# A change to a kernel

A Trainium2 kernel in raw Bass. Each change is traced through the code before it is run; then its result is given, and at the end why.

## The inputs

From the reference program:

~~~python
kernel_name = 'mk_xattn_ffn_d2_seqx_r4_824b05'
~~~

The reference program's inputs, by name, type and shape:

~~~text
x: float32 [16, 100, 256]
ctx_1024: float32 [16, 361, 256]
L0_xattn_Wq: float32 [256, 256]
L0_xattn_bq: float32 [256]
L0_xattn_Wk: float32 [256, 256]
L0_xattn_bk: float32 [256]
L0_xattn_Wv: float32 [256, 256]
L0_xattn_bv: float32 [256]
L0_xattn_Wo: float32 [256, 256]
L0_xattn_bo: float32 [256]
L0_ffn_gate_w: float32 [8, 256]
L0_ffn_expert_bias: float32 [8]
L0_ffn_w_up: float32 [8, 352, 256]
L0_ffn_w_down: float32 [8, 256, 352]
L0_ffn_shared_w_up: float32 [352, 256]
L0_ffn_shared_w_down: float32 [256, 352]
L1_xattn_W_q: float32 [256, 256]
L1_xattn_W_k: float32 [256, 256]
L1_xattn_W_v: float32 [256, 256]
L1_xattn_W_o: float32 [256, 256]
L1_ffn_weight: float32 [256, 256]
L1_ffn_bias: float32 [256]
~~~

## The kernel

This version passes the check below. Parts that the changes do not touch are left out, as marked.

~~~python
import concourse.bass as bass
from concourse import mybir
from contextlib import ExitStack
F32 = mybir.dt.float32
BF16 = mybir.dt.bfloat16
I32 = mybir.dt.int32
ALU = mybir.AluOpType
ACT = mybir.ActivationFunctionType
AX = mybir.AxisListType
BATCH, TOK, KEYS, DM = 16, 100, 361, 256
NH, HD = 16, 16
P = 128
KC = DM // P
HPC = P // HD
ROWS = NH * TOK
NT = -(-ROWS // P)
LAST_ROWS = ROWS - (NT - 1) * P
NG = -(-NT // 2)
KCH = [(c * P, min(P, KEYS - c * P)) for c in range(-(-KEYS // P))]
NKC = len(KCH)
KPAD = NKC * P
# ... lines 22 to 28 left out
NGR = NH // HPG
# ... lines 30 to 41 left out
BLK = 32
NB = DM // BLK
FP6_MAX = 7.5
ROUND_TO_GRID = 1.5 * 2.0 ** 20
GONE = -1.0e30
PICKED = 1.0e30
TICKS = 4 * NG
CG = 32
PER_Q = P // CG
SECOND = 4
# ... lines 52 to 56 left out
        self.off, self.par = off, off % 2
    def n(self, per_batch, more=0):
        return self.off * per_batch + more
class Step:
    def __init__(self, off):
        self.off = off
    def batch(self, lag):
# ... lines 64 to 83 stand in the diff
    def wait_full(self, eng, step, use):
        wait(eng, self.full, self.before(step, use) + 1)
    def wait_read(self, eng, step, use):
        wait(eng, self.free, self.before(step, use) + 1)
def attention_ffn_kernel(nc, a, out):
    with ExitStack() as ctx:
        def sb(name, shape, dt=F32):
            return ctx.enter_context(nc.sbuf_tensor(name, shape, dt))
        def sem(name):
            return ctx.enter_context(nc.semaphore(name))
# ... lines 94 to 99 left out
        ident = sb("ident_sb", [P, P])
# ... lines 101 to 103 left out
        minus_half = sb("minus_half", [P, 1])
# ... lines 105 to 113 left out
        mv = sb("mv", [TOK, 4, 2])
        rstd = sb("rstd", [TOK, 4])
        XN = [sb(f"XN{n}", [TOK, DM]) for n in range(4)]
# ... lines 117 to 130 left out
        WT = [sb(f"WT{n}", [P, KPAD]) for n in range(2)]
        E1 = [sb(f"E1_{n}", [P, KPAD]) for n in range(2)]
# ... lines 133 to 135 left out
        PT0, PT1 = sb("PT0", [P, NKC, ROWS]), sb("PT1", [P, NKC, ROWS])
# ... lines 137 to 142 left out
        X3 = sb("X3", [TOK, DM])
# ... lines 144 to 155 left out
        qs = sb("qs", [P, 3, 2 * NB])
        QW = [sb(f"QW{n}", [TOK, DM]) for n in range(4)]
        def pb(name):
            return ctx.enter_context(nc.psum_tensor(name, [P, 512], F32))
        S0 = [pb("S0a"), pb("S0b")]
        S1 = pb("S1")
        TB = pb("TB")
# ... lines 163 to 165 left out
        PA, PB = pb("PA"), pb("PB")
        early_loaded, wv0_loaded, late_loaded = sem("early_loaded"), sem("wv0_loaded"), sem("late_loaded")
        zeroed = sem("zeroed")
        x_loaded, ctx_loaded, ctx1_loaded, stored = sem("x_loaded"), sem("ctx_loaded"), sem("ctx1_loaded"), sem("stored")
        moe_staged, moe_cast = sem("moe_staged"), sem("moe_cast")
        wff_loaded, wff_scaled, wff_rounded, wff_binade = sem("wff_loaded"), sem("wff_scaled"), sem("wff_rounded"), sem("wff_binade")
        wff_y, wff_full, wff_ready = sem("wff_y"), sem("wff_full"), sem("wff_ready")
        dve_chain, gp_chain = sem("dve_chain"), sem("gp_chain")
        sp_settled = sem("sp_settled")
        pe_settled, dve_settled, gp_settled = sem("pe_settled"), sem("dve_settled"), sem("gp_settled")
        s0_full, v1_ready, s0_read, nb0_ready = sem("s0_full"), sem("v1_ready"), sem("s0_read"), sem("nb0_ready")
        r_ready, e0_ready, er_ready, w0_ready = sem("r_ready"), sem("e0_ready"), sem("er_ready"), sem("w0_ready")
        s1_full, nb1_ready, e1_ready = sem("s1_full"), sem("nb1_ready"), sem("e1_ready")
        c0_full, c1_full, cx0_ready, cx1_ready = sem("c0_full"), sem("c1_full"), sem("cx0_ready"), sem("cx1_ready")
        c_cleared = sem("c_cleared")
# ... lines 181 to 186 stand in the diff
        gates_ready = sem("gates_ready")
        xe0_ready, xe1_ready, hs_ready, h_ready = sem("xe0_ready"), sem("xe1_ready"), sem("hs_ready"), sem("h_ready")
        scale_ready, y_ready, binade_ready, xd_ready, x4_ready = sem("scale_ready"), sem("y_ready"), sem("binade_ready"), sem("xd_ready"), sem("x4_ready")
        LAST_AT = 2
        def pt0_of(k):
# ... lines 192 to 221 stand in the diff
        def rows_of(t):
            return LAST_ROWS if t == NT - 1 else P
        def quads_of(t):
            done = lambda u: (ROWS if u == NT - 1 else (u + 1) * P) // (PER_Q * TOK)
# ... lines 226 to 231 stand in the diff
            return NR - 1 if t == NT - 1 else t % (NR - 1)
        def r_of(t):
            return R[turn(t)]
# ... lines 235 to 241 stand in the diff
            return (b.par + t // 2) % 2 * 2 + t % 2
        EARLY_SP = [("wk0", W["wk0"]), ("ident", ident)]
        EARLY_ACT = [("wq0", W["wq0"]), ("bk0", bk0), ("groupmask", groupmask), ("bq0", bq0)]
        N_EARLY = len(EARLY_SP) + len(EARLY_ACT)
        LATE = [("wo0", W["wo0"]), ("wq1", W["wq1"]), ("wk1", W["wk1"]), ("wv1", W["wv1"]),
# ... lines 247 to 261 left out
        def on_grid(eng, link, linked, marks, bufs, n, cols, ready, ops):
            y, two_e, w, o = (x[:, :] for x in bufs)
            tt, ts = eng.tensor_tensor, eng.tensor_scalar
            for op in ops:
                if op:
                    linked(marks["grid"])
                if op == 0:
                    ins = ts(w, two_e, ROUND_TO_GRID, 1.0, ALU.mult, ALU.mult)
                if op == 1:
                    ins = tt(o, y, w, ALU.add)
                if op == 2:
                    ins = tt(o, o, w, ALU.subtract)
                if op == 3:
                    ins = tt(w, o, y, ALU.subtract)
                if op == 4:
                    ins = ts(two_e, two_e, 1.0 / 16, 1.0, ALU.mult, ALU.mult)
                if op == 5:
                    ins = tt(w, w, two_e, ALU.subtract)
                if op == 6:
                    ins = ts(w, w, 0.0, 2.0, ALU.is_ge, ALU.mult)
                if op == 7:
                    ins = tt(w, w, two_e, ALU.mult)
                if op == 8:
                    ins = tt(o, o, w, ALU.subtract)
                if op == 9:
                    scale = qs[0:n, 1, 0:cols // BLK].unsqueeze(2).to_broadcast([n, cols // BLK, BLK])
                    o3 = o.rearrange("p (b k) -> p b k", k=BLK)
                    tt(o3, o3, scale, ALU.mult).then_inc(ready, 1)
                else:
                    marks["grid"] = link(ins)
        block = ctx.enter_context(nc.Block())
        @block.sync
        def _(sp):
            def load(dst, name, s):
                src = a[name]
                if dst.shape[0] == P and len(dst.shape) == 3:
                    src = src.rearrange("(c p) n -> p c n", p=P)
# ... lines 299 to 301 left out
            def step(st):
                first = st.off
# ... lines 304 to 327 left out
                if first == 0:
                    for part in range(MOE_STAGES):
# ... lines 330 to 335 left out
                        else:
                            src = a["w_down"][es]
# ... lines 338 to 366 left out
        def _(pe):
# ... lines 368 to 387 left out
            def scores0(b, tiles):
                for t in tiles:
                    if t in (0, HALF):
                        pe.wait_ge(qb0_ready, b.n(KC, 2 if t else 1))
                    wait(pe, e0_ready, b.n(NT, t - 1))
                    wait(pe, s0_read, b.n(NT, t - 1))
                for t in tiles:
                    ps, K = S0[alt(b, t)], K0[b.par]
                    if t == NT - 1:
                        for c in range(KC):
                            last = mm(ps[0:LAST_ROWS, 0:KEYS], QL0[:, c, :], K[:, c, :], start=(c == 0), stop=(c == KC - 1))
                    else:
                        g, piece = place_of(t)
# ... lines 401 to 412 stand in the diff
                    for c, (_, kn) in enumerate(KCH):
                        for j, h in enumerate(heads[q]):
                            last = mm(C[j * CG:j * CG + VW, q * TOK:(q + 1) * TOK], V[b.par][0:kn, c, h, :],
                                      PT[0:kn, c, h * TOK:(h + 1) * TOK], start=(c == 0), stop=(c == NKC - 1))
                if t == NT - 1:
                    last.then_inc(full, 1)
# ... lines 419 to 423 left out
            def transposed(bank, ps, st, use, src, n=TOK):
                bank.wait_free(pe, st, use)
                for c in range(KC):
                    last = nc.tensor.transpose(ps[:, c * TOK:(c + 1) * TOK], src[:, c * P:(c + 1) * P], ident[0:n, 0:n])
                last.then_inc(bank.full, 1)
            def keys(bank, ps, st, use, w, m, cx):
                bank.wait_free(pe, st, use)
                return project(lambda c: cx[:, c, :], lambda c: W[w][:, c, m * P:(m + 1) * P], ps[:, 0:KEYS])
            def values(bank, ps, st, use, w, c, cx):
                bank.wait_free(pe, st, use)
                k0, kn = KCH[c]
                return project(lambda k: W[w][:, k, :], lambda k: cx[:, k, k0:k0 + kn], ps[0:kn, 0:DM])
            def transposes0(st, k):
                t, lag = pt0_of(k)
# ... lines 438 to 444 stand in the diff
                else:
                    (t, lag), s = pt0_of(k if k == LAST_AT else k - 1), st
                    b = st.batch(lag)
                if b:
                    if QUAD0_OF.get(t) == 0:
                        wait(pe, cx0_ready, b.n(1))
                        if not st.batch(1):
                            B.wait_read(pe, Step(st.off - 1), "v0_0")
                            B.wait_read(pe, Step(st.off - 1), "v0_2")
                            A.wait_read(pe, Step(st.off - 1), "v0_1")
                    T.wait_read(pe, s, ("pt0", t))
# ... lines 456 to 462 stand in the diff
            def second_weighted(st, b, t):
                if b:
                    if 0 in quads_of(t):
                        wait(pe, cx1_ready, b.n(1))
                        if st.batch(1):
                            pe.wait_ge(gates_ready, st.batch(1).n(1, 1))
                    if t == 0:
# ... lines 470 to 476 stand in the diff
                    pe.wait_ge(qb1_ready, b.n(KC, 2 if t else 1))
                    pe.wait_ge(k1_ready, b.n(KC, 2 if t else 1))
# ... lines 479 to 485 stand in the diff
            def expert_up(st, u):
                if u == 0:
                    A.wait_read(pe, st, "xeT0")
                    if st.off == 1:
                        pe.wait_ge(moe_cast, MOE_STAGES)
# ... lines 491 to 496 left out
                last.then_inc(A.full, 1)
            def expert_down(st, u):
                pe.wait_ge(h_ready, st.batch(1).n(len(UPS), u + 1))
# ... lines 500 to 503 left out
                if u == len(UPS) - 1:
                    last.then_inc(B.full, 1)
# ... lines 506 to 527 left out
            def work(st, k):
                prep, att0, mid, att1, tail = (st.batch(x) for x in (-1, 0, 1, 2, 3))
# ... lines 530 to 542 left out
                if prep and k == 5:
                    pe.wait_ge(ctx_loaded, prep.n(16, 16))
                    values(B, PB, st, "v0_0", "wv0", 0, ctxT).then_inc(B.full, 1)
                if mid:
                    if k == 5:
                        values(A, PA, st, "v1_0", "wv1", 0, ctxT1).then_inc(A.full, 1)
                        pe.wait_ge(cx0_ready, mid.n(1, 1))
                        transposed(B, PB, st, "cx0T", CX0[:, :, :].rearrange("p h d -> p (h d)"))
                    if k == 6:
                        B.wait_read(pe, st, "cx0T")
                        B.wait_free(pe, st, "out0")
                        project(lambda c: W["wo0"][:, c, :], lambda c: CXT0[:, c, :], PB[0:TOK, 0:DM]).then_inc(B.full, 1)
                        values(A, PA, st, "v1_1", "wv1", 1, ctxT1).then_inc(A.full, 1)
                    if k == 9:
                        pe.wait_ge(xn_ready[1], mid.n(1, 1))
                        transposed(A, PA, st, "xn1T", XN[1])
                    if k == 10:
                        A.wait_read(pe, st, "xn1T")
                        B.wait_free(pe, st, "gate")
                        project(lambda c: gate_w[:, c, :], lambda c: XNT[1][:, c, :], PB[0:TOK, 0:NE]).then_inc(B.full, 1)
                        A.wait_free(pe, st, "sh_up")
                        for h in range(NHC):
                            last = project(lambda c: XNT[1][:, c, :], lambda c: sw_up[:, c, h * P:(h + 1) * P], PA[:, h * TOK:(h + 1) * TOK])
                        last.then_inc(A.full, 1)
# ... lines 567 to 578 stand in the diff
                if prep:
                    if k == 8:
                        keys(A, PA, st, "k0a", "wk0", 0, ctxT).then_inc(A.full, 1)
                    if k == 13:
                        keys(A, PA, st, "k0b", "wk0", 1, ctxT).then_inc(A.full, 1)
                    if k == 11:
                        pe.wait_ge(xn_ready[0], prep.n(1, 1))
                        transposed(B, PB, st, "xn0T", XN[0])
                        values(A, PA, st, "v0_1", "wv0", 1, ctxT).then_inc(A.full, 1)
                    if k == 12:
                        queries0(st, prep)
                if mid:
                    if k in (15, 16):
                        half = k - 15
                        bank, ps = ((A, PA), (B, PB))[half]
# ... lines 594 to 601 left out
                        last.then_inc(bank.full, 1)
# ... lines 603 to 621 left out
                if tail:
# ... lines 623 to 625 left out
                    if k == 25:
                        B.wait_read(pe, st, "xqT")
                        B.wait_free(pe, st, "ff")
                        project(lambda c: w_ff_q[:, c, :], lambda c: XNT[3][:, c, :], PB[0:TOK, 0:DM]).then_inc(B.full, 1)
            def step(st):
                prep, att0, mid, att1, tail = (st.batch(x) for x in (-1, 0, 1, 2, 3))
# ... lines 632 to 640 left out
                for k in range(TICKS):
                    if k % 4 == 2:
                        if k // 4 == NG - 1:
                            if prep:
                                A.wait_read(pe, st, "k0a" if st.off == FIRST_STEP else "k0b")
                                scores0(prep, (0, 1))
                        elif att0:
                            t = 2 * (k // 4 + 1)
                            scores0(att0, range(t, min(t + 2, NT)))
                    if mid and k == FIRST_UP:
                        expert_up(st, 0)
                    work(st, k)
                    if k % 2 == 0 and k not in (LAST_AT, 4):
# ... lines 654 to 676 stand in the diff
        @block.scalar
        def _(act):
            def read(bank, st, use, pairs, func=ACT.Copy):
                bank.wait_full(act, st, use)
                for n, (dst, src, bias) in enumerate(pairs):
                    last = nc.scalar.activation(dst, src, func if bias is None else ACT.Identity, **({} if bias is None else {"bias": bias}))
                last.then_inc(bank.free, 1)
            def read_tokens(bank, ps, st, use, dst, bias=None):
                if bias is None:
                    read(bank, st, use, [(dst[:, :, :], ps[:, 0:KC * TOK].rearrange("p (c n) -> p c n", c=KC), None)])
                else:
                    read(bank, st, use, [(dst[:, c, :], ps[:, c * TOK:(c + 1) * TOK], bias[:, c:c + 1]) for c in range(KC)])
# ... lines 689 to 697 stand in the diff
                        dst = PT[:, :, :].rearrange("p c (g r) -> p c g r", g=NGR)[:, :, :, PIECES * P:GROWS]
                        src = src.rearrange("p c (g r) -> p c g r", g=NGR)
                    else:
                        g, piece = place_of(t)
                        dst = PT[:, :, g * GROWS + piece * P:g * GROWS + (piece + 1) * P]
                read(T, st, use, [(dst, src, None)])
            def exp_rest(b, t):
                n = rows_of(t)
                act.wait_ge(r_ready, b.n(NT, t + 1))
                wait(act, w0_ready, b.n(NT, t - 1))
                nc.scalar.activation(ER[alt(b, t)][0:n, :], r_of(t)[0:n, :], ACT.Exp, bias=nb0_of(t)).then_inc(er_ready, 1)
# ... lines 709 to 711 left out
            def hidden_units(st, u):
# ... lines 713 to 715 left out
                wait(act, h_ready, st.batch(1).n(len(UPS), max(u - 2, 0)))
# ... lines 717 to 729 left out
            def work(st, k):
# ... lines 731 to 733 left out
                prep, att0, mid, att1, tail = (st.batch(x) for x in (-1, 0, 1, 2, 3))
                hidden = lambda x: PA[:, 0:NHC * TOK].rearrange("p (c n) -> p c n", c=NHC)
                if mid:
                    if k == 0:
                        wait(act, k1_ready, mid.n(KC))
# ... lines 739 to 746 left out
                if mid:
# ... lines 748 to 754 left out
                    if k == 10:
                        wait(act, gates_ready, mid.n(1))
                        if tail:
                            act.wait_ge(cx1_ready, tail.n(1, 1))
                        B.wait_full(act, st, "gate")
# ... lines 760 to 771 stand in the diff
                        read(A, st, "k0a", [(K0[prep.par][:, 0, :], PA[:, 0:KEYS], bk0[:, 0:1])])
                    if k == 13:
                        read(A, st, "k0b", [(K0[prep.par][:, 1, :], PA[:, 0:KEYS], bk0[:, 1:2])])
                    if k == 11:
                        read_tokens(B, PB, st, "xn0T", XNT[0])
                        read_values(A, PA, st, "v0_1", V0[prep.par], 1)
                    if k == 12:
                        wait(act, qb0_ready, prep.n(KC))
                        read_tokens(A, PA, st, "q0", QT, bq0)
                if mid:
                    if k == FIRST_UP:
                        hidden_units(st, 0)
                    if k in (15, 16):
                        half = k - 15
                        bank, ps = ((A, PA), (B, PB))[half]
# ... lines 787 to 820 left out
                if st.off == 1 and k == 1:
                    act.wait_ge(wff_full, 1)
                    nc.scalar.activation(w_ff_q[:, :, :], S1[:, 0:KC * DM].rearrange("p (c n) -> p c n", c=KC), ACT.Copy).then_inc(wff_ready, 1)
            def exp_all(b, t):
# ... lines 825 to 827 left out
                wait(act, w0_ready, b.n(NT, t - 2 if t < 3 else t - 3))
                nc.scalar.activation(E[ebuf(b, t)][0:n, :], S0[q][0:n, 0:KEYS], ACT.Exp, bias=nb0_of(t)).then_inc(e0_ready, 1)
            def step(st):
                prep, att0, mid, att1, tail = (st.batch(x) for x in (-1, 0, 1, 2, 3))
                if st.off == 1:
                    act.wait_ge(late_loaded, 16 * N_LATE)
                for k in range(TICKS):
                    if k == 0 and mid:
                        exp_rest(mid, NT - 1)
                    if k >= 4 and k % 4 < 2 and att0:
                        exp_rest(att0, 2 * (k // 4 - 1) + k % 4)
                    if k % 4 == 1 and att0:
                        for t in range(k // 4 * 2, min(k // 4 * 2 + 2, NT)):
# ... lines 841 to 851 stand in the diff
            for name, dst in EARLY_ACT:
                src = a[name]
                if name == "wq0":
                    src = src.rearrange("(c p) n -> p c n", p=P)
                act.dma_start(dst[:], src).then_inc(early_loaded, 16)
# ... lines 857 to 862 left out
        def _(dve):
            chain = [0]
            def link(ins):
                chain[0] += 1
                ins.then_inc(dve_chain, 1)
                return chain[0]
            def linked(n):
                dve.wait_ge(dve_chain, n)
# ... lines 871 to 875 left out
            def layer_mv(n):
                linked(marks["s", n])
                nc.vector.bn_aggr(mv[:, n, :], stats[:, n, :]).then_inc(mv_ready[n], 1)
            def reciprocals(b, C, rec, ready, key):
                dve.wait_ge(ready, b.n(1, 1))
                marks[key] = link(nc.vector.reciprocal(rec[:, :], turned(C)[:, :, HD]))
            def normalise(C, CX, rec, ready, key):
                linked(marks[key])
                nc.vector.tensor_tensor(CX[:, :, :], turned(C)[:, :, 0:HD],
                                        rec[:, :].unsqueeze(2).to_broadcast([TOK, NH, HD]), ALU.mult).then_inc(ready, 1)
# ... lines 886 to 924 stand in the diff
                        dve.wait_ge(stored, tail.n(16, 16))
                        nc.vector.tensor_tensor(X4[tail.par][:, :], PB[0:TOK, 0:DM], X3[:, :], ALU.add).then_inc(B.free, 1)
                    if h == 55:
                        B.wait_read(dve, st, "ff")
                        dve.sem_inc(x4_ready, 1)
                if mid:
# ... lines 931 to 934 left out
                    if h == 13:
                        B.wait_full(dve, st, "out0")
                        dve.wait_ge(xb_ready, mid.n(1, 1))
                        nc.vector.tensor_tensor(X1[:, :], PB[0:TOK, 0:DM], X[mid.par][:, :], ALU.add).then_inc(B.free, 1)
# ... lines 939 to 944 left out
                    if h == 44:
                        B.wait_full(dve, st, "moe")
                        nc.vector.tensor_tensor(X2[mid.par][:, :], PB[0:TOK, 0:DM], X1[:, :], ALU.add).then_inc(B.free, 1)
# ... lines 948 to 950 left out
                    if h == 46:
                        layer_mv(2)
                if prep:
                    if h == 16:
                        dve.wait_ge(x_loaded, prep.n(16, 16))
# ... lines 956 to 962 stand in the diff
                    dve.wait_ge(s1_full, b1.n(NT, t + 1))
                    nc.vector.tensor_reduce(nb1[0:n, t:t + 1], s1_bank(b1, t)[0:n, 0:KEYS], AX.X, ALU.max, negate=True).then_inc(nb1_ready, 1)
                if st.off == 0:
                    if h == 2:
                        dve.wait_ge(wff_loaded, 16)
                        marks["w"] = link(nc.vector.tensor_reduce(qs[:, 0, :], WQW[0].rearrange("p (b k) -> p b k", k=BLK), AX.X, ALU.max,
                                                                  apply_absolute_value=True))
                    if h == 3:
                        linked(marks["w"])
                        marks["w"] = link(nc.vector.tensor_scalar(qs[:, 1, :], qs[:, 0, :], 1.0 / FP6_MAX, 1e-30, ALU.mult, ALU.max))
                    if h == 4:
                        linked(marks["w"])
                        nc.vector.reciprocal(qs[:, 2, :], qs[:, 1, :]).then_inc(wff_scaled, 1)
                    if h == 8:
                        dve.wait_ge(wff_y, 1)
                        marks["w"] = link(nc.vector.tensor_scalar(WQW[1].bitcast(I32), WQW[0].bitcast(I32), 0x7F800000, None, ALU.bitwise_and))
# ... lines 979 to 984 stand in the diff
                    return
                if q == 45:
                    B.wait_read(dve, st, "gate")
                    marks["g"] = link(nc.vector.tensor_scalar(gsc, gexp, 1.0, None, ALU.add))
                if q == 46:
                    linked(marks["g"])
                    marks["g"] = link(nc.vector.reciprocal(gsc, gsc))
# ... lines 992 to 1003 left out
                if q == 51:
                    linked(marks["g"])
                    wait(dve, xe1_ready, mid.n(1))
                    nc.vector.scalar_tensor_tensor(gates[:, :], gmark[:, 0:NE], 0.5 * PICKED, gsc, ALU.is_ge, ALU.mult).then_inc(gates_ready, 1)
            def step(st):
                b = st.batch(0)
                for g in range(NG):
                    tiles = [t for t in (2 * g, 2 * g + 1) if t < NT]
                    for r in range(TOPK_ROUNDS):
                        k = 4 * g + r
                        if b:
                            for t in tiles:
                                n, q = rows_of(t), alt(b, t)
                                src = S0[q][0:n, 0:KEYS] if r == 0 else r_of(t)[0:n, :]
# ... lines 1018 to 1026 left out
                                ins = nc.vector.max(out=V8[0:n, q, r, :], in_=src)
# ... lines 1028 to 1037 left out
                        if b:
                            for t in tiles:
                                n, q = rows_of(t), alt(b, t)
                                src = S0[q][0:n, 0:KEYS] if r == 0 else r_of(t)[0:n, :]
# ... lines 1042 to 1047 left out
                                ins = nc.vector.match_replace(out=r_of(t)[0:n, :], in_to_replace=V8[0:n, q, r, :], in_values=src, imm_value=GONE)
# ... lines 1049 to 1069 left out
        def _(gp):
            chain, marks = [0], {}
            def link(ins):
                chain[0] += 1
                ins.then_inc(gp_chain, 1)
                return chain[0]
            def linked(n):
                gp.wait_ge(gp_chain, n)
# ... lines 1078 to 1101 left out
            def scaled(dst, n, cols, src, ready):
                inv = qs[0:n, 2, 0:cols // BLK].unsqueeze(2).to_broadcast([n, cols // BLK, BLK])
# ... lines 1104 to 1111 left out
            def step(st):
                prep, att0, mid, att1, tail = (st.batch(x) for x in (-1, 0, 1, 2, 3))
                for k in range(TICKS):
# ... lines 1115 to 1132 left out
                    if mid:
# ... lines 1134 to 1141 left out
                        if k == 13:
                            gp.wait_ge(gates_ready, mid.n(1, 1))
# ... lines 1144 to 1147 left out
                        if k == 25:
                            wait(gp, s1_full, mid.n(NT, -NT))
                            linked(marks["k"])
                            for h in range(KC):
                                nc.gpsimd.tensor_tensor(K1[mid.par][:, h, :], KP[:, h, :], KS[:, h, :], ALU.add).then_inc(k1_ready, 1)
                        if k == 24:
                            layer_norm(mid, X2[mid.par][:, :], 2)
                    if att1:
                        if k == 1:
                            gp.wait_ge(q1_swapped, att1.n(32, 32))
                            c = rope_c[:, 0:TOK].unsqueeze(1).to_broadcast([P, KC, TOK])
                            s = rope_s[:, 0:TOK].unsqueeze(1).to_broadcast([P, KC, TOK])
                            link(nc.gpsimd.tensor_tensor(QR[:, 0], QR[:, 0], c, ALU.mult))
                            linked(link(nc.gpsimd.tensor_tensor(QR[:, 1], QR[:, 1], s, ALU.mult)))
                            marks["q"] = link(nc.gpsimd.tensor_tensor(QR[:, 0], QR[:, 0], QR[:, 1], ALU.add))
                        if k in (2, 3):
                            h = k - 2
                            wait(gp, s1_full, att1.n(NT, 0 if h else SEAM + 1 - NT))
# ... lines 1166 to 1177 stand in the diff
                            gp.wait_ge(binade_ready, tail.n(1, 1))
                            settle()
                        if k in GRID and att0:
                            on_grid(nc.gpsimd, link, linked, marks, QW, TOK, DM, xd_ready, GRID[k])
                    if prep:
                        if k == 9:
                            layer_norm(prep, X[prep.par][:, :], 0)
                        if st.off == FIRST_STEP and k == 14:
                            gp.wait_ge(early_loaded, 16 * N_EARLY)
                            nc.gpsimd.tensor_copy(ident16[:, :], ident[:, :])
                        if k in (14, 23):
                            h = (k - 14) // 9
                            A.wait_read(gp, st, "q0")
                            if att0:
                                gp.wait_ge(s0_full, att0.n(NT, (HALF, NT)[h]))
# ... lines 1193 to 1196 left out
                    if att0 and k == 15:
                        if st.off == 0:
                            gp.wait_ge(late_loaded, 16 * N_LATE)
                        gp.wait_ge(xn_ready[0], att0.n(1, 1))
                        nc.gpsimd.tensor_tensor(X[att0.par][:, :], X[att0.par][:, :], bo0[:, :], ALU.add).then_inc(xb_ready, 1)
# ... lines 1202 to 1223 left out
def _rope_tables():
    import numpy as np
    f = np.arange(0, HD, 2, dtype=np.float32) / np.float32(HD)
    inv = (np.float32(1.0) / np.power(np.float32(10000.0), f)).astype(np.float32)
# ... lines 1228 to 1236 left out
    last = p[:, None] // HD % HPG == PIECES
# ... lines 1238 to 1268 left out
~~~

## The check

Each version is built for the chip and then run in the instruction-level simulator with its race detector on. The run must end, and the outputs must be finite and agree with the reference within bounds. A version can fail by a data race, a semaphore race, a deadlock, NaN or inf, wrong values, a read of memory that it has not written, or a refusal by the build. The simulator fills memory that was never written with NaN and refuses most reads of bytes that still belong to an earlier tile.

## Change 1, to the kernel above

~~~diff
--- before.py
+++ after.py
@@ -64,20 +64,27 @@
         b = self.off - lag
         return Batch(b) if 0 <= b < BATCH else None
 FIRST_STEP, LAST_STEP = -1, 18
+def step_has(off, lag):
+    return 0 <= off - lag < BATCH
 def wait(eng, sem, value):
     if value > 0:
         eng.wait_ge(sem, value)
 class Bank:
     def __init__(self, full, free, plan, first=()):
-        self.full, self.free, self.plan, self.first = full, free, plan, [(u, -1) for u in first]
+        self.full, self.free, self.plan = full, free, plan
+        self.first = [(u, -1) for u in first]
+    def uses(self, step):
+        if callable(self.plan):
+            return self.plan(step)
+        return self.first if step.off == FIRST_STEP and self.first else self.plan
     def before(self, step, use):
         n = 0
         for j in range(FIRST_STEP, step.off):
-            n += sum(0 <= j - lag < BATCH for _, lag in self.plan)
-        for u, lag in (self.first if step.off == FIRST_STEP else self.plan):
+            n += sum(step_has(j, lag) for _, lag in (self.plan(Step(j)) if callable(self.plan) else self.plan))
+        for u, lag in self.uses(step):
             if u == use:
                 break
-            n += 0 <= step.off - lag < BATCH
+            n += step_has(step.off, lag)
         return n
     def wait_free(self, eng, step, use):
         wait(eng, self.free, self.before(step, use))
@@ -181,6 +188,7 @@
         ct0_ready, ct1_ready, c0_turned, c1_turned = sem("ct0_ready"), sem("ct1_ready"), sem("c0_turned"), sem("c1_turned")
         mv_ready = [sem(f"mv_ready{n}") for n in range(4)]
         xn_ready = [sem(f"xn_ready{n}") for n in range(4)]
+        rstd_ready = sem("rstd_ready")
         x1_ready, xb_ready, x3b_ready = sem("x1_ready"), sem("xb_ready"), sem("x3b_ready")
         qb0_ready, qb1_ready, k1_ready = sem("qb0_ready"), sem("qb1_ready"), sem("k1_ready")
         k1_swapped, q1_swapped = sem("k1_swapped"), sem("q1_swapped")
@@ -192,30 +200,39 @@
             if k == LAST_AT:
                 return (NT - 1, 1)
             return (k // 2 - 2, 0) if k % 2 and k > 3 else None
-        def second(k, first):
-            t, lag = (k - first) // 2, 2
-            if t < 0:
-                t, lag = t + TICKS // 2, 3
-            return (t, lag) if (k - first) % 2 == 0 and t < NT else None
-        def s1_of(k):
-            return second(k, SECOND)
-        def e1_of(k):
-            return second(k, SECOND + 1)
-        def pt1_of(k):
-            return second(k, SECOND + 2)
+        LATER = {6: 2, 7: 4, 8: 4, 9: 4, 10: 4, 11: 4, 12: 4}
+        def begins(b, t):
+            if b == BATCH - 2:
+                later = LATER.get(t, 0)
+            else:
+                later = 2 if b == BATCH - 1 else 0
+            return TICKS * (b + 2) + SECOND + 2 * t + later
+        TILE_AT = {begins(b, t): (t, b) for b in range(BATCH) for t in range(NT)}
+        def second(st, k, behind):
+            at = TILE_AT.get(TICKS * st.off + k - behind)
+            return (at[0], st.off - at[1]) if at else None
+        def s1_of(st, k):
+            return second(st, k, 0)
+        def e1_of(st, k):
+            return second(st, k, 1)
+        def pt1_of(st, k):
+            return second(st, k, 2)
         def alone(b):
             return b.off + 2 >= BATCH
-        plan_a, plan_b, plan_t = [], [], []
+        plan_a, plan_b = [], []
         plan_a += [("k1a", 1), ("v1_0", 1), ("v1_1", 1), ("cx1T", 3), ("k0a", -1), ("xn1T", 1), ("sh_up", 1), ("v0_1", -1), ("q0", -1),
                    ("k0b", -1), ("xeT0", 1)]
         plan_a += [(f"up{x}", 1) for x in range(len(UPS))] + [("xn2T", 1), ("q1", 1)]
         plan_b += [("k1b", 1), ("v0_0", -1), ("cx0T", 1), ("out0", 1), ("v0_2", -1), ("out1", 3), ("gate", 1), ("xn0T", -1), ("v1_2", 1), ("xeT1", 1),
                    ("moe", 1), ("xqT", 3), ("ff", 3)]
-        for k in range(TICKS):
-            if pt0_of(k):
-                plan_t.append((("pt0", pt0_of(k)[0]), pt0_of(k)[1]))
-            if pt1_of(k):
-                plan_t.append((("pt1", pt1_of(k)[0]), pt1_of(k)[1]))
+        def plan_t(step):
+            plan = []
+            for k in range(TICKS):
+                if pt0_of(k):
+                    plan.append((("pt0", pt0_of(k)[0]), pt0_of(k)[1]))
+                if pt1_of(step, k):
+                    plan.append((("pt1", pt1_of(step, k)[0]), pt1_of(step, k)[1]))
+            return plan
         A = Bank(sem("bank_a_full"), sem("bank_a_read"), plan_a, ("k0a", "q0", "k0b", "v0_1"))
         B = Bank(sem("bank_b_full"), sem("bank_b_read"), plan_b, ("xn0T", "v0_0", "v0_2"))
         T = Bank(sem("bank_t_full"), sem("bank_t_read"), plan_t)
@@ -226,6 +243,8 @@
             return range(done(t - 1) if t else 0, done(t))
         def place_of(t):
             return 2 * (t // HALF) + t % 2, t % HALF // 2
+        def tail_shift(st):
+            return 4 if st.off > BATCH else 0
         def turned(C):
             return C[0:TOK, 0:NQ * P].rearrange("p (h d) -> p h d", h=NH)
         def turn(t):
@@ -235,7 +254,9 @@
         def nb0_of(t):
             return nb0[0:rows_of(t), turn(t):turn(t) + 1]
         def s1_bank(b, t):
-            return S0[0] if alone(b) and t % 2 else S1
+            return S0[0] if alone(b) and alt(b, t) else S1
+        def turn_bank(use, b, t):
+            return S0[1] if use == "pt1" and alone(b) and alt(b, t) else TB
         def alt(b, t):
             return (b.par + t) % 2
         def ebuf(b, t):
@@ -401,12 +422,16 @@
                         c, p0 = g // 2, g % 2 * GP
                         last = mm(ps[0:P, 0:KEYS], QB0[p0:p0 + GP, c, piece * P:(piece + 1) * P], K[p0:p0 + GP, c, :])
                     last.then_inc(s0_full, 1)
-            def transposes(st, use, src, n):
-                T.wait_free(pe, st, use)
+            def transposes(st, use, b, src, n):
+                ps = turn_bank(use[0], b, use[1])
+                if use[0] == "pt1" and alone(b) and (b.off, use[1]) != (BATCH - 2, 0):
+                    wait(pe, T.free, T.before(st, use) - 1)
+                else:
+                    T.wait_free(pe, st, use)
                 if n != P:
                     settle()
                 for c in range(NKC):
-                    last = nc.tensor.transpose(TB[:, c * P:c * P + n], src[0:n, c * P:(c + 1) * P], ident[0:n, 0:n])
+                    last = nc.tensor.transpose(ps[:, c * P:c * P + n], src[0:n, c * P:(c + 1) * P], ident[0:n, 0:n])
                 last.then_inc(T.full, 1)
             def weighted(b, t, C, PT, V, full, quads, heads):
                 for q in quads:
@@ -438,7 +463,7 @@
                 b = st.batch(lag)
                 if b:
                     pe.wait_ge(w0_ready, b.n(NT, t + 1))
-                    transposes(st, ("pt0", t), WT[alt(b, t)], rows_of(t))
+                    transposes(st, ("pt0", t), b, WT[alt(b, t)], rows_of(t))
             def weighted0(st, k):
                 if k == 0:
                     t, b, s = NT - 2, st.batch(1), Step(st.off - 1)
@@ -456,7 +481,7 @@
                     weighted(b, t, C0, PT0, V0, c0_full, [QUAD0_OF[t]] if t in QUAD0_OF else [], QUADS0)
             def weighted1(st, k):
                 for late in (0, 1):
-                    at = second(k, SECOND + 3 + late)
+                    at = second(st, k, 3 + late)
                     b = st.batch(at[1]) if at else None
                     if b and alone(b) == bool(late):
                         second_weighted(st, b, at[0])
@@ -470,7 +495,7 @@
                         if not st.batch(1):
                             A.wait_read(pe, Step(st.off - 1), "v1_0")
                             B.wait_read(pe, Step(st.off - 1), "v1_2")
-                    T.wait_read(pe, Step(b.off + 2 + (2 * t + SECOND + 2) // TICKS), ("pt1", t))
+                    T.wait_read(pe, Step((begins(b.off, t) + 2) // TICKS), ("pt1", t))
                     weighted(b, t, C1, PT1, V1, c1_full, quads_of(t), [range(q * PER_Q, (q + 1) * PER_Q) for q in range(NQ)])
             def scores1(st, b, t):
                 if t in (0, SEAM):
@@ -479,7 +504,7 @@
                 if not alone(b):
                     wait(pe, e1_ready, b.n(NT, t))
                 else:
-                    wait(pe, e1_ready, b.n(NT, max(t - 1, 0)))
+                    wait(pe, e1_ready, b.n(NT, t - 1 if (b.off, t) != (BATCH - 2, 0) else 0))
                     if t == 1:
                         pe.wait_ge(e0_ready, NT * BATCH)
                 scores(s1_bank(b, t), QB1, K1[b.par], t).then_inc(s1_full, 1)
@@ -567,12 +592,13 @@
                 if prep and k == 7:
                     values(B, PB, st, "v0_2", "wv0", 2, ctxT).then_inc(B.full, 1)
                 if tail:
-                    if k == 5:
+                    d = tail_shift(st)
+                    if k == 5 + d:
                         turn_back(tail, C1, CT1, ct1_ready, c1_turned)
-                    if k == 7:
+                    if k == 7 + d:
                         pe.wait_ge(cx1_ready, tail.n(1, 1))
                         transposed(A, PA, st, "cx1T", CX1[:, :, :].rearrange("p h d -> p (h d)"))
-                    if k == 8:
+                    if k == 8 + d:
                         A.wait_read(pe, st, "cx1T")
                         B.wait_free(pe, st, "out1")
                         project(lambda c: W["wo1"][:, c, :], lambda c: CXT1[:, c, :], PB[0:TOK, 0:DM]).then_inc(B.full, 1)
@@ -654,23 +680,23 @@
                         weighted0(st, k)
                     if mid and FIRST_UP <= k < FIRST_UP + len(UPS) - 1:
                         expert_up(st, k - FIRST_UP + 1)
-                    b1 = st.batch(s1_of(k)[1]) if s1_of(k) else None
+                    b1 = st.batch(s1_of(st, k)[1]) if s1_of(st, k) else None
                     if b1 and alone(b1):
-                        scores1(st, b1, s1_of(k)[0])
+                        scores1(st, b1, s1_of(st, k)[0])
                     if k % 2 == 0:
                         weighted1(st, k)
                     if pt0_of(k):
                         transposes0(st, k)
-                    if pt1_of(k) and st.batch(pt1_of(k)[1]):
-                        t, b = pt1_of(k)[0], st.batch(pt1_of(k)[1])
+                    if pt1_of(st, k) and st.batch(pt1_of(st, k)[1]):
+                        t, b = pt1_of(st, k)[0], st.batch(pt1_of(st, k)[1])
                         pe.wait_ge(e1_ready, b.n(NT, t + 1))
-                        transposes(st, ("pt1", t), E1[alt(b, t)], rows_of(t))
+                        transposes(st, ("pt1", t), b, E1[alt(b, t)], rows_of(t))
                     if k % 2 == 1:
                         weighted1(st, k)
                     if k == LAST_AT:
                         weighted0(st, k)
                     if b1 and not alone(b1):
-                        scores1(st, b1, s1_of(k)[0])
+                        scores1(st, b1, s1_of(st, k)[0])
             pe.wait_ge(zeroed, N_ZEROED)
             pe.wait_ge(c_cleared, 1)
             run_steps(pe, step)
@@ -689,9 +715,9 @@
             def read_values(bank, ps, st, use, V, c):
                 kn = KCH[c][1]
                 read(bank, st, use, [(V[0:kn, c, :, 0:HD], ps[0:kn, 0:DM].rearrange("p (h d) -> p h d", h=NH), None)])
-            def read_weights(st, use, PT, t):
+            def read_weights(st, use, b, PT, t):
                 n = rows_of(t)
-                src = TB[:, 0:KPAD].rearrange("p (c n) -> p c n", c=NKC)[:, :, 0:n]
+                src = turn_bank(use[0], b, t)[:, 0:KPAD].rearrange("p (c n) -> p c n", c=NKC)[:, :, 0:n]
                 dst = PT[:, :, t * P:t * P + n]
                 if PT is PT0:
                     if t == NT - 1:
@@ -760,12 +786,12 @@
                         nc.scalar.activation(gexp, PB[0:TOK, 0:NE], ACT.Exp, scale=-1.0).then_inc(B.free, 1)
                         wait(act, hs_ready, mid.n(1))
                         read(A, st, "sh_up", [(HS[:, :, :], hidden(0), None)], ACT.Relu)
-                if tail and k == 4:
+                if tail and k == 4 + tail_shift(st):
                     act.wait_ge(c1_full, tail.n(1, 1))
                     nc.scalar.activation(CT1[:, :, :].rearrange("p q n -> p (q n)"), C1[:, 0:NQ * TOK], ACT.Copy).then_inc(ct1_ready, 1)
                 if prep and k == 7:
                     read_values(B, PB, st, "v0_2", V0[prep.par], 2)
-                if tail and k == 7:
+                if tail and k == 7 + tail_shift(st):
                     read_tokens(A, PA, st, "cx1T", CXT1)
                 if prep:
                     if k == 8:
@@ -841,11 +867,11 @@
                             exp_all(att0, t)
                     work(st, k)
                     if pt0_of(k) and st.batch(pt0_of(k)[1]):
-                        read_weights(st, ("pt0", pt0_of(k)[0]), PT0, pt0_of(k)[0])
-                    if pt1_of(k) and st.batch(pt1_of(k)[1]):
-                        read_weights(st, ("pt1", pt1_of(k)[0]), PT1, pt1_of(k)[0])
-                    if e1_of(k) and st.batch(e1_of(k)[1]):
-                        t, b = e1_of(k)[0], st.batch(e1_of(k)[1])
+                        read_weights(st, ("pt0", pt0_of(k)[0]), st.batch(pt0_of(k)[1]), PT0, pt0_of(k)[0])
+                    if pt1_of(st, k) and st.batch(pt1_of(st, k)[1]):
+                        read_weights(st, ("pt1", pt1_of(st, k)[0]), st.batch(pt1_of(st, k)[1]), PT1, pt1_of(st, k)[0])
+                    if e1_of(st, k) and st.batch(e1_of(st, k)[1]):
+                        t, b = e1_of(st, k)[0], st.batch(e1_of(st, k)[1])
                         n, q = rows_of(t), alt(b, t)
                         act.wait_ge(nb1_ready, b.n(NT, t + 1))
                         nc.scalar.activation(E1[q][0:n, 0:KEYS], s1_bank(b, t)[0:n, 0:KEYS], ACT.Exp, bias=nb1[0:n, t:t + 1]).then_inc(e1_ready, 1)
@@ -886,39 +912,48 @@
             def side(st, h):
                 prep, att0, mid, att1, tail = (st.batch(x) for x in (-1, 0, 1, 2, 3))
                 if tail:
-                    if h == 12:
+                    d = 2 * tail_shift(st)
+                    if h == 12 + d:
                         reciprocals(tail, C1, rec1, c1_turned, "r1")
-                    if h == 13:
+                    if h == 13 + d:
                         normalise(C1, CX1, rec1, cx1_ready, "r1")
-                    if h == 17:
+                    if h == 17 + d:
                         B.wait_full(dve, st, "out1")
                         nc.vector.tensor_tensor(X3[:, :], PB[0:TOK, 0:DM], X2[tail.par][:, :], ALU.add).then_inc(B.free, 1)
-                    if h == 18:
+                    if h == 18 + d:
                         B.wait_read(dve, st, "out1")
                         layer_stats(X3[:, :], 3)
-                    if h == 19:
+                    if h == 19 + d:
                         layer_mv(3)
-                    if h == 25:
+                    if h == 20 + d and st.off == LAST_STEP:
+                        dve.wait_ge(rstd_ready, 1)
+                        nc.vector.tensor_scalar(XN[3][:, :], X3[:, :], mv[:, 3, 0:1], rstd[:, 3:4], ALU.subtract, ALU.mult).then_inc(xn_ready[3], 1)
+                    if h == 25 + d:
                         dve.wait_ge(xn_ready[3], tail.n(1, 1))
                         marks["q"] = link(nc.vector.tensor_reduce(qs[0:TOK, 0, 0:NB], XN[3][:, :].rearrange("p (b k) -> p b k", k=BLK),
                                                                   AX.X, ALU.max, apply_absolute_value=True))
-                    if h == 26:
+                    if h == 26 + d:
                         linked(marks["q"])
                         marks["q"] = link(nc.vector.tensor_scalar(qs[0:TOK, 1, 0:NB], qs[0:TOK, 0, 0:NB], 1.0 / FP6_MAX, 1e-30, ALU.mult, ALU.max))
-                    if h == 27:
+                    if h == 27 + d:
                         linked(marks["q"])
                         nc.vector.reciprocal(qs[0:TOK, 2, 0:NB], qs[0:TOK, 1, 0:NB]).then_inc(scale_ready, 1)
-                    if h == 32:
+                    if h == 35 and st.off == LAST_STEP:
+                        dve.wait_ge(scale_ready, tail.n(1, 1))
+                        inv = qs[0:TOK, 2, 0:NB].unsqueeze(2).to_broadcast([TOK, NB, BLK])
+                        nc.vector.tensor_tensor(QW[0][:, :].rearrange("p (b k) -> p b k", k=BLK), XN[3][:, :].rearrange("p (b k) -> p b k", k=BLK),
+                                                inv, ALU.mult).then_inc(y_ready, 1)
+                    if h == 32 + d // 2:
                         dve.wait_ge(y_ready, tail.n(1, 1))
                         marks["q"] = link(nc.vector.tensor_scalar(QW[1][:, :].bitcast(I32), QW[0][:, :].bitcast(I32),
                                                                   0x7F800000, None, ALU.bitwise_and))
-                    if h == 34:
+                    if h == 34 + d // 2:
                         linked(marks["q"])
                         nc.vector.tensor_scalar(QW[1][:, :], QW[1][:, :], 1.0, None, ALU.max).then_inc(binade_ready, 1)
-                    if 36 <= h < 41 and not att0:
-                        if h == 36:
+                    if 40 <= h < 47 and not att0:
+                        if h == 40:
                             dve.wait_ge(binade_ready, tail.n(1, 1))
-                        on_grid(nc.vector, link, linked, marks, QW, TOK, DM, xd_ready, range(2 * (h - 36), 2 * (h - 35)))
+                        joined_grid(h - 40)
                     if h == 54:
                         B.wait_full(dve, st, "ff")
                         dve.wait_ge(x3b_ready, tail.n(1, 1))
@@ -956,7 +991,7 @@
                         layer_stats(X[prep.par][:, :], 0)
                     if h == 17:
                         layer_mv(0)
-                at = e1_of(h // 2) if h % 2 else None
+                at = e1_of(st, h // 2) if h % 2 else None
                 b1 = st.batch(at[1]) if at else None
                 if b1:
                     t, n = at[0], rows_of(at[0])
@@ -979,6 +1014,29 @@
                     if h == 9:
                         linked(marks["w"])
                         nc.vector.tensor_scalar(WQW[1], WQW[1], 1.0, None, ALU.max).then_inc(wff_binade, 1)
+            def joined_grid(op):
+                y, two_e, w, o = (x[:, :] for x in QW)
+                tt, stt = nc.vector.tensor_tensor, nc.vector.scalar_tensor_tensor
+                if op:
+                    linked(marks["grid"])
+                if op == 0:
+                    ins = stt(w, two_e, ROUND_TO_GRID, y, ALU.mult, ALU.add)
+                if op == 1:
+                    ins = stt(o, two_e, -ROUND_TO_GRID, w, ALU.mult, ALU.add)
+                if op == 2:
+                    ins = tt(w, o, y, ALU.subtract)
+                if op == 3:
+                    ins = stt(w, two_e, -1.0 / 16, w, ALU.mult, ALU.add)
+                if op == 4:
+                    ins = stt(w, w, 0.0, two_e, ALU.is_ge, ALU.mult)
+                if op == 5:
+                    ins = stt(o, w, -1.0 / 8, o, ALU.mult, ALU.add)
+                if op == 6:
+                    scale = qs[0:TOK, 1, 0:NB].unsqueeze(2).to_broadcast([TOK, NB, BLK])
+                    o3 = o.rearrange("p (b k) -> p b k", k=BLK)
+                    tt(o3, o3, scale, ALU.mult).then_inc(xd_ready, 1)
+                else:
+                    marks["grid"] = link(ins)
             def gating(st, q):
                 mid = st.batch(1)
                 if not mid:
@@ -1166,12 +1224,17 @@
                             linked(marks["q"])
                             by_head(QB1, h, QR[:, 0, h, :], qb1_ready)
                     if tail:
-                        if k == 10:
+                        d = tail_shift(st)
+                        if k == 10 + d and st.off == LAST_STEP:
+                            gp.wait_ge(mv_ready[3], tail.n(1, 1))
+                            linked(link(nc.gpsimd.tensor_scalar(rstd[:, 3:4], mv[:, 3, 1:2], 1e-5, None, ALU.add)))
+                            nc.gpsimd.tensor_tensor(rstd[:, 3:4], rstd[:, 3:4], minus_half[0:TOK, :], ALU.pow).then_inc(rstd_ready, 1)
+                        if k == 10 + d and st.off != LAST_STEP:
                             layer_norm(tail, X3[:, :], 3)
-                        if k == 14:
+                        if k == 14 + d and st.off != LAST_STEP:
                             gp.wait_ge(scale_ready, tail.n(1, 1))
                             scaled(QW[0], TOK, DM, XN[3][:, :], y_ready)
-                        if k == 15:
+                        if k == 15 + d:
                             gp.wait_ge(xn_ready[3], tail.n(1, 1))
                             nc.gpsimd.tensor_tensor(X3[:, :], X3[:, :], bff[:, :], ALU.add).then_inc(x3b_ready, 1)
                         if k == 17 and att0:
~~~

### Trace

1. Inventory, in the diff's order.
 - `Bank` accepts a callable plan. `before` evaluates it per step and `uses` picks the list for the current step.
 - Semaphore `rstd_ready` is new.
 - `LATER`, `begins` and `TILE_AT` replace the static `second`; `plan_t` becomes a function of the step.
 - `tail_shift` gives 4 ticks when `st.off > 16`.
 - `s1_bank` picks `S0[0]` by `alt`. `turn_bank` sends alternate "pt1" transposes of batches 14 and 15 to `S0[1]`.
 - PE `transposes` waits for one read fewer there; `weighted1`, `second_weighted` and `scores1` follow the new schedule.
 - PE and ACT tail work shifts, and ACT `read_weights` reads from `turn_bank`.
 - DVE tail work shifts. At step 18 it does the normalise and the scaling, and `joined_grid` has 7 ops over `QW`. GpSimd produces `rstd` alone at step 18.

2. Constants. ROWS = 1600, NT = 13, the last tile has 64 rows, NG = 7, TICKS = 28. Ordinary batches give `begins` = 28(b+2)+4+2t. Tile 0 is at k=4 of step b+2, tile 11 at k=26, and tile 12 at k=0 of step b+3, exactly the old table.

3. Batch 14 (start 28·16).
 - t=0..5 begin at k=4..14, t=6 at 18, t=7 at 22, t=8 at 24, t=9 at 26.
 - t=10 begins at k=0 of step 17, t=11 at 2, t=12 at 4.
 - Batch 15 (start 28·17, later 2): t=0 at k=6, t=8 at 22, t=9 at 24, t=10 at 26. t=11 is at k=0 of step 18 and t=12 at k=2.
 - No two tiles share a `TILE_AT` key.

4. Is `S0[1]` free for its first transposition? That is batch 14 t=1, at step 16 k=8. Earlier in PE order, `scores1` for t=1 at k=6 waits `e0_ready` at `NT * BATCH`, and `transposes0` at k=2 waits `w0_ready` for tile 12 of batch 15. The tile's weights follow `r_ready`, `er_ready` and `w0_ready`, so its exp and match reads of `S0` are behind. That access closes on `pe.wait_ge(w0_ready, b.n(NT, t + 1))`.

5. Does the relaxed wait protect alternation? Batch 14 uses TB for even t and `S0[1]` for odd t. It ends with t=12 in TB, and batch 15 t=0 has alt=1, so `S0[1]`. Consecutive uses alternate, and the use two back is the same bank. With a correct index, `T.before(st, use) - 1` covers it. Tile (14,0) takes the full wait, after pt0 and pt1 uses of TB at k=2. The scheme is sound provided `before` returns the true index.

6. Does `before` return the true index? It walks `for u, lag in self.uses(step)` and stops at `if u == use: break`. The key is `("pt1", t)`, without batch or lag. It therefore needs every t to occur at most once per step. Transposes sit at `begins + 2`:
 - Step 16: pt0 12 and pt1 12 (batch 13) at k=2. Then batch 14 t=0..5 at k=6..16, t=6 at 20, t=7 at 24, t=8 at 26.
 - Step 17: batch 14 t=9 at k=0, t=10 at 2, t=11 at 4, t=12 at 6. Then batch 15 t=0 at 8, up to t=8 at 24 and t=9 at 26.
 - Step 18: batch 15 t=10 at 0, t=11 at 2, t=12 at 4.
 Key `("pt1", 9)` stands twice in step 17, at k=0 with lag 3 and at k=26 with lag 2. Every lookup for batch 15 t=9 stops at the first.

7. Values. Uses of T before step 17: pt0 208 (16·13), pt1 of batches 0 to 13 182 (14·13), batch 14 t=0..8 9; total 399. So `before(Step 17, ("pt1", 9))` = 399. For batch 15 t=9 the true number is 399 + 4 + 9 = 412.
 - ACT `bank.wait_full` waits T.full ≥ 400; it should be 413.
 - PE waits T.free ≥ 398; it should be 411.
 - `second_weighted` waits T.free ≥ 400; it should be 413.

8. Does something else save PE's write? Batch 15 t=9 has alt 0, so TB, last held by t=7. PE at k=24 runs `weighted1` for t=7 (begins 20 plus 4), with a true `T.wait_read`, before the transposition at k=26. This side is ordered.

9. Does something else save ACT's read? At k=25 ACT runs the exp of t=9 (behind 1) and increments `e1_ready`. At k=26 it does `work`, then `read_weights` of TB, whose only wait is T.full ≥ 400, long met (the read of t=8 already waited for 412). PE issues the transposition only after `pe.wait_ge(e1_ready, b.n(NT, t + 1))`, an increment made by ACT just before. Could ACT `work` at k=26, partly left out, wait on PE? Bank work at tick 26 comes from `work(st, k)` on PE, which stands before the transposition in PE's queue, so its completion would not cover it. ACT's read of TB and PE's write of TB are unordered. Besides the race, these are two engines on one PSUM bank, which the Trainium skill's PSUM page says the hardware neither arbitrates nor stalls.

10. The follow-on. Batch 15 t=9 is consumed at begins + 4, step 18 k=0. `quads_of(9)`: 1152//400 = 2 and 1280//400 = 3, so quad 2 is multiplied there. PE then reads the PT1 columns of tile 9 after T.free ≥ 400 only. `scores1` for t=11 just before waits `e1_ready` for ten tiles of the batch, which ACT posts ahead of its copy to PT1. So PT1 has a second unordered pair.

11. Tail work. Step 17: batch 14 tile 12 is weighted at k=8; ACT copies C1 at k=8 behind `c1_full`, DVE takes reciprocals at h=20 and normalises at h=21. The first quad of batch 15 finishes with t=3 at k=16 behind `cx1_ready`. The chain goes forward.

12. Step 18: DVE h=27 aggregates, gp k=14 raises `rstd_ready`, DVE h=28 writes XN[3], h=35 writes QW[0] after `scale_ready` (same side call, increment first), and h=36 waits `y_ready`. There is no circular wait. The printed lines give one increment each per batch, except `rstd_ready`, which is raised once, at step 18.

13. `joined_grid` arithmetic: w = R·2e + y, o = w − R·2e, w = o − y − 2e/16, w = (w ≥ 0)·2e, o −= w/8. The old form subtracts 2·(2e/16), the same amount. Each op is linked to its predecessor. Operands are all SBUF, legal on VectorE.

14. Weighing. The build has legal operands, and the low waits cannot cause a deadlock. The duplicate key weakens ACT's wait on every schedule, so the first failure forecast is a data race on TB in step 17, tick 26, followed by one on PT1. Wrong values would only be its consequence.

Verdict before the run: it fails with a data race (chance of passing: 4 in 100).

### Result

The version failed with a data race.

~~~text
PsumBankConflict: PSUM bank conflict (core 0): PE WRITE(TB) and the earlier Activation READ(TB) both use PSUM bank 3, partitions 0-31, and nothing orders them: the earlier instruction is Activation instruction #1685 and engine PE is only synchronized with Activation instructions through #1684.
Prior Instruction I-13163 : ACT Activation wait:S[bank_t_full]>=400 out=[dt.float32@PT1_set+1152:[[4800, 128], [1600, 3], [1, 128]]] in=[dt.float32@TB_set:[[512, 128], [1, 384]], 0, 1, 0] func=ActivationFunctionType.Copy  update:S[bank_t_read]++1
Current Instruction I-9021 :  PE Matmult wait:S[bank_t_read]>=398 out=[dt.float32@TB_set:[[512, 128], [1, 128]]] in=[dt.float32@ident_sb_set:[[128, 128], [1, 128]], dt.float32@E1_0_set:[[384, 128], [1, 128]]] start_tensor_calc=True stop_tensor_calc=True is_transpose=True tile_size=(128, 128) tile_position=(0, 0) 
~~~

## Trying a fix

Steps 6 to 9 already found this. The message's `bank_t_full`>=400 on ACT and `bank_t_read`>=398 on PE both come from index 399, where batch 15 t=9 has 412; PT1 offset 1152 is tile 9. Each "pt1" key must also name its batch, in the plan and all three lookups.

~~~diff
--- before.py
+++ after.py
@@ -232,5 +232,5 @@
                     plan.append((("pt0", pt0_of(k)[0]), pt0_of(k)[1]))
                 if pt1_of(step, k):
-                    plan.append((("pt1", pt1_of(step, k)[0]), pt1_of(step, k)[1]))
+                    plan.append((("pt1", pt1_of(step, k)[0], step.off - pt1_of(step, k)[1]), pt1_of(step, k)[1]))
             return plan
         A = Bank(sem("bank_a_full"), sem("bank_a_read"), plan_a, ("k0a", "q0", "k0b", "v0_1"))
@@ -496,5 +496,5 @@
                             A.wait_read(pe, Step(st.off - 1), "v1_0")
                             B.wait_read(pe, Step(st.off - 1), "v1_2")
-                    T.wait_read(pe, Step((begins(b.off, t) + 2) // TICKS), ("pt1", t))
+                    T.wait_read(pe, Step((begins(b.off, t) + 2) // TICKS), ("pt1", t, b.off))
                     weighted(b, t, C1, PT1, V1, c1_full, quads_of(t), [range(q * PER_Q, (q + 1) * PER_Q) for q in range(NQ)])
             def scores1(st, b, t):
@@ -691,5 +691,5 @@
                         t, b = pt1_of(st, k)[0], st.batch(pt1_of(st, k)[1])
                         pe.wait_ge(e1_ready, b.n(NT, t + 1))
-                        transposes(st, ("pt1", t), b, E1[alt(b, t)], rows_of(t))
+                        transposes(st, ("pt1", t, b.off), b, E1[alt(b, t)], rows_of(t))
                     if k % 2 == 1:
                         weighted1(st, k)
@@ -870,5 +870,5 @@
                         read_weights(st, ("pt0", pt0_of(k)[0]), st.batch(pt0_of(k)[1]), PT0, pt0_of(k)[0])
                     if pt1_of(st, k) and st.batch(pt1_of(st, k)[1]):
-                        read_weights(st, ("pt1", pt1_of(st, k)[0]), st.batch(pt1_of(st, k)[1]), PT1, pt1_of(st, k)[0])
+                        read_weights(st, ("pt1", pt1_of(st, k)[0], st.batch(pt1_of(st, k)[1]).off), st.batch(pt1_of(st, k)[1]), PT1, pt1_of(st, k)[0])
                     if e1_of(st, k) and st.batch(e1_of(st, k)[1]):
                         t, b = e1_of(st, k)[0], st.batch(e1_of(st, k)[1])
~~~

The four lines build the same three-part key, unique within a step, so ACT waits for 413 fills, PE for 411 reads before the transposition and 413 before the product. `use[0]` and `use[1]` keep their meaning, and "pt0" keys are already unique. PE issues the transposition without needing ACT's later copy, so the higher counts close no circle. The remaining risk is a second fault in step 18, which the stop in step 17 may have hidden; the printed order there looks sound. Chance of passing: 88 in 100.

The patched version passed the check.

The run confirms that the four changed lines end the race, and the check finds no second fault behind it in step 17 or 18; the patched version was not run on a chip. The patch cures the fault: it restores the true counts, adds no order beyond them and gives up nothing of the change. The hunks were tested together, so none is proven alone. No other printed key needs mending, since the "pt0" keys and the names in `plan_a` and `plan_b` occur once per step.

## Why change 1 failed

The rule comes from `Bank.before`: a counted wait by itself orders a pair only if its value is not below the true count of that use, so a first-match lookup gives every use its true count only if keys occur once per step. The old static `second` gave each tile one tick of the 28-tick period, so no tile number could repeat in a step. A chip would be harmed: ACT can copy tile 7's leftovers into PT1, and two engines on one bank and quadrant at once raise an error and spoil data.

The trace in hindsight. The forecast was right. Steps 6 and 7 decided it, with the duplicate key and the count of earlier uses. Step 9 named the pair and explained why `e1_ready` does not cover it. Step 6's list for step 16 leaves out batch 13's tile 11 at k=0, which repeats no key.

Step 9 partly leaned on ACT `work` that is left out; the message confirms that nothing there orders the pair. Step 10's second pair on PT1 was not reached by the failing run. It is likely real, and the patched version does not have it, since its `T.wait_read` uses the batch in the key. Steps 11 to 13 on the tail and `joined_grid` are supported in the simulator by the patched version, which keeps those lines.

To carry over. When a schedule is shifted so that tiles of two batches share a step, list the keys of each counted bank plan for that step and check that none repeats. A first-match lookup otherwise gives the later use the count of the earlier one, a wait that can be met too early.
